# A change to a kernel

A Trainium2 kernel in raw Bass. Each change is traced through the code before it is run; then its result is given, and at the end why.

## The inputs

From the reference program:

~~~python
kernel_name = 'mk_flamingo_gated_d1_seqx_r4_1186a5'
~~~

The reference program's inputs, by name, type and shape:

~~~text
x: float32 [32, 256, 256]
ctx_2048: float32 [32, 77, 512]
g_xattn: float32 [1]
g_ffn: float32 [1]
L0_xattn_Wq: float32 [256, 1024]
L0_xattn_Wkv: float32 [512, 2048]
L0_xattn_null_kv: float32 [2, 64]
L0_xattn_Wout: float32 [1024, 256]
L0_xattn_ln_scale: float32 [256]
L0_xattn_ln_bias: float32 [256]
L0_ffn_Wr: float32 [256, 32]
L0_ffn_br: float32 [32]
L0_ffn_Wg_s: float32 [256, 128]
L0_ffn_bg_s: float32 [128]
L0_ffn_Wu_s: float32 [256, 128]
L0_ffn_bu_s: float32 [128]
L0_ffn_Wd_s: float32 [128, 256]
L0_ffn_bd_s: float32 [256]
L0_ffn_Wg: float32 [32, 256, 128]
L0_ffn_bg: float32 [32, 128]
L0_ffn_Wu: float32 [32, 256, 128]
L0_ffn_bu: float32 [32, 128]
L0_ffn_Wd: float32 [32, 128, 256]
L0_ffn_bd: float32 [32, 256]
~~~

## The kernel

This version passes the check below. Parts that the changes do not touch are left out, as marked.

~~~python
from collections import namedtuple
from contextlib import ExitStack
import concourse.bass as bass
from concourse import mybir
F32 = mybir.dt.float32
F32R = mybir.dt.float32r
I32 = mybir.dt.int32
U32 = mybir.dt.uint32
ACT = mybir.ActivationFunctionType
ALU = mybir.AluOpType
AX = mybir.AxisListType
P = 128
B, N, D = 32, 256, 256
M, CTX = 77, 512
J = M + 1
HEADS, DH = 16, 64
INNER = HEADS * DH
PAIRS = HEADS // 2
HP = PAIRS // 2
TT = N // P
DC, CC = D // P, CTX // P
T = B * N
SCALE = DH ** -0.5
LN_EPS, OUT_EPS = 1e-5, 1e-6
ROUTED, TOPK = 32, 8
I = 128
EW = 2 * DC * I + D
PACKED = EW + 2
LOWEST = -3.0e38
PAGE = 512
PQ = PAGE // P
PAGES = T * TOPK // PAGE + ROUTED
OPENED = PAGES - 1
FILLS = PAGES // 4
DENSE = T // PAGE
BATCHES = PAGE // N
ROUNDS = DENSE + OPENED
DEPTH = 4
XT = 3
OWNERS = (5, 6)
LATE = (15, 12, 13, 14)
EARLY = DENSE - len(LATE)
SUMMED_FIRST = range(BATCHES * min(LATE), BATCHES * max(LATE))
ONES = slice(3 * ROUTED, 3 * ROUTED + 2)
CG, CBLOCKS = 8, 2
CGROUPS = B // CG
CROWS = CG * M
CBATCHES = CG // CBLOCKS
CCOLS = CROWS // CBLOCKS
CTILES = -(-CROWS // P)
CRING = ["K00", "K01", "C4"] + [f"K0{i}" for i in range(2, PAIRS)] + [f"K1{i}" for i in range(PAIRS)] + [
    "V00", "V01", "V10", "V11", "C0", "V20", "V21", "C1", "V30", "V31", "C2", "V40", "V41", "C3"]
CBANK = 8
PIECE, STAGES = 1024, 4
COLS = PIECE // CC
CTURN = -(-len(CRING) // CBANK) * CBANK
KPART = 2
KSLOTS = 3
VSLOTS = 2
RING = ["X", "N2", "Oa", "T0a", "Ob", "T1a", "L", "Q0", "T1b", "Q1", "PV0a", "PV0b", "T2a", "R", "T3a", "Q2", "T3b", "Q3",
        "PV1a", "PV1b"]
BANK = {"X": 1, "N2": 2, "Oa": 3, "T0a": 0, "Ob": 3, "T1a": 1, "L": 2, "Q0": 0, "T1b": 1, "Q1": 2, "PV0a": 1, "PV0b": 0, "R": 3,
        "T2a": 2, "T3a": 1, "Q2": 0, "T3b": 3, "Q3": 2, "PV1a": 1, "PV1b": 0}
NBANK = 4
EVICTED = [n for n in RING if n[0] not in "OLR"]
UNITS = 2 * TT
REST = J - DH
BUFFERS = 3
FLIGHT = 4
ROUTE_AFTER = {"T1a": ["logits", "top", "mask"], "PV0b": ["placed"], "Q3": ["opened", "page", "moved", "slot"],
               "PV1a": ["key"], "PV1b": ["kept"]}
ROUTE = ["biased", "logits", "top", "without_top", "mask", "placed", "opened", "over", "page", "moved", "owner", "page_shift",
         "over_shift", "cursor", "grown", "slot", "key", "page_end", "top_key", "kept"]
WEIGH = ["divisor", "affinity", "picked", "total", "total_safe", "total_inv", "weight"]
Stores = namedtuple("Stores", "x1 weights scattered x2 x2_ahead shared_split stack_placed")
Kept = namedtuple("Kept", "index weight of_key weighed summed")
Programs = namedtuple("Programs", "sync gpsimd scalar vector tensor")
def runs(name, b):
    if name in ("N2", "L", "R"):
        return 2 <= b <= B + 1
    if name[0] == "O":
        return 1 <= b <= B
    return 0 <= b < B if name[0] in "TP" else -1 <= b < B - 1
def fills_by(b):
    return 0 if b < 0 else min(FILLS, 3 * (b + 1), 9 + 2 * (b - 2), 13 + (b - 4))
def nth(names, name, b):
    return (b + 1) * len(names) + (names.index(name) + 1)
def split_product(eng, out, left, right, start=True, stop=True):
# ... lines 89 to 94 stand in the diff
    return batch * len(WEIGH) + WEIGH.index(name) + 1
def iterations(step):
    for b in range(-2, B + 2):
        step(b, b % 2, b // 2)
def counted(names, semaphore):
    left_out = [0]
    def skip():
        left_out[0] += 1
    def signal(instruction):
        instruction.then_inc(semaphore, 1 + left_out[0])
        left_out[0] = 0
    return skip, signal
def context_phase(nc, ctx, dram, ident, wq, wo, x_rows, norm, opened_by):
    def sb(name, shape, dt=F32):
        return ctx.enter_context(nc.sbuf_tensor(name, shape, dt))
    def sem(name):
        return ctx.enter_context(nc.semaphore(name))
    wkv = [sb(f"wkv_{s}", [P, CC, 2 * INNER], F32R) for s in "hl"]
    stage = [sb(f"stage{i}", [P, PIECE]) for i in range(STAGES - 1)] + [opened_by]
    rows = sb("ctx_rows", [P, CTILES, CTX])
    ctxT = [sb(f"ctxT_{s}", [P, CC, CROWS], F32R) for s in "hl"]
    keys = [[sb(f"keys{i}_{s}", [P, CBATCHES, KPART, 2 * J], F32R) for s in "hl"] for i in range(KSLOTS)]
    null_k = sb("null_k", [P, 1])
    values = [sb(f"values{i}", [P, 2, INNER], F32R) for i in range(VSLOTS)]
    banks = [ctx.enter_context(nc.psum_tensor(f"bank{i}", [P, 512], F32)) for i in range(CBANK)]
    w_loaded = [sem(f"w_loaded{i}") for i in range(STAGES)]
    w_hi, w_lo, made = sem("w_hi"), sem("w_lo"), sem("made0")
    rows_loaded = [sem(f"ctx_rows_loaded{t}") for t in range(CTILES)]
    keys_stored = [sem(f"keys_stored{i}") for i in range(KSLOTS)]
    values_stored = [sem(f"values_stored{i}") for i in range(VSLOTS)]
    full, hi, lo = sem("full"), sem("hi"), sem("lo")
    null_loaded, keys_zeroed, null_hi = sem("null_loaded"), sem("keys_zeroed"), sem("null_hi")
    minus_half = sb("minus_half0", [P, 1])
    sums = [sb(f"tile_sums{i}", [P, TT, 6]) for i in range(BUFFERS)]
    tile_loaded = [sem(f"tile_loaded{i}") for i in range(BUFFERS)]
    tile_measured, moments_done, rstd_set = sem("tile_measured"), sem("moments_done"), sem("rstd_set")
    x_tiles = dram["x"].rearrange("b (t p) d -> b p t d", p=P)
    def x_slot(batch):
        return 1 + (batch - 1) % 2 if batch else 0
    def tile_sums(batch, t):
        return sums[x_slot(batch)][:, t, :]
    pieces = [(dram["Wkv"].rearrange("(c p) n -> p c n", p=P)[:, :, j:j + COLS], [w[:, :, j:j + COLS] for w in wkv], 1.0)
              for j in range(0, 2 * INNER, COLS)]
    pieces += [(dram["Wq"][c * P:(c + 1) * P, :], [w[:, c, :] for w in wq], SCALE) for c in range(DC)]
    of_piece = PIECE // D
    pieces += [(dram["Wout"].rearrange("(c p) n -> p c n", p=P)[:, q:q + of_piece, :], [w[:, q:q + of_piece, :] for w in wo], 1.0)
               for q in range(0, PAIRS, of_piece)]
    def staged(i):
        shape = pieces[i][1][0].shape
        s = stage[i % STAGES][:, :]
        return s.rearrange("p (c n) -> p c n", c=shape[1]) if len(shape) == 3 else s
    ctx_rows = dram["ctx"].rearrange("b m c -> (b m) c")
    keys_out = [dram[f"keys_{s}"].rearrange("b p f -> p b f") for s in "hl"]
    def size(t):
        return min(P, CROWS - t * P)
    def bank(name):
        return banks[CRING.index(name) % CBANK]
    def made_in(name, g):
        return g < CGROUPS - 1 if name in ("C0", "C1", "C2", "C3") else g >= 0
    def at(names, name, g):
        return (g + 1) * len(names) + names.index(name) + 1
    def key_unit(name, g):
        return PAIRS // KPART * (g * CBLOCKS + int(name[1])) + int(name[2]) // KPART
    halves = [(slice(0, DH), 0), (slice(DH, P), J)]
    def value_unit(name, g):
        return g * CTILES + int(name[1])
    with nc.Block() as block:
        @block.sync
        def _(sp):
            def load_rows(t, g):
                sp.dma_start(rows[0:size(t), t, :], ctx_rows[g * CROWS + t * P:g * CROWS + t * P + size(t), :]).then_inc(rows_loaded[t], 16)
            def load_x(batch):
                if batch >= 3:
                    sp.wait_ge(tile_measured, batch - 1)
# ... lines 169 to 186 left out
            def step(g):
                for name in CRING:
                    if not made_in(name, g):
                        continue
                    if name[0] == "K" and int(name[2]) % KPART == KPART - 1:
                        i, unit = int(name[1]), key_unit(name, g)
                        first = int(name[2]) // KPART * KPART * 2 * J
                        sp.wait_ge(lo, at(CRING, name, g))
                        for out, tile in zip(keys_out, keys[unit % KSLOTS]):
                            sp.dma_start(out[:, g * CG + i * CBATCHES:g * CG + (i + 1) * CBATCHES, first:first + KPART * 2 * J],
# ... lines 197 to 221 left out
            for i in range(KSLOTS):
                sp.wait_ge(keys_stored[i], 32 * len(range(i, CGROUPS * CBLOCKS * (PAIRS // KPART), KSLOTS)))
        @block.gpsimd
        def _(pool):
# ... lines 226 to 234 left out
            for g in range(CGROUPS):
# ... lines 236 to 242 left out
                pool.tensor_tensor(rstd, rstd, minus_half[:, 0:1].broadcast_to([P, CG * TT]), ALU.pow).then_inc(rstd_set, 1)
# ... lines 244 to 247 left out
        def _(act):
# ... lines 249 to 253 left out
            def step(g):
                for name in CRING:
# ... lines 256 to 260 left out
                    if name[0] == "K":
                        pair, unit = int(name[2]), key_unit(name, g)
                        if pair % KPART == 0 and unit >= KSLOTS:
                            act.wait_ge(keys_stored[unit % KSLOTS], 32 * (unit // KSLOTS))
                        for half, col in halves:
                            last = act.activation(keys[unit % KSLOTS][0][half, :, pair % KPART, col:col + M],
# ... lines 267 to 286 left out
            for slot in keys:
                for half, col in halves:
                    last = act.activation(slot[0][half, :, :, col + M], null_k[half, 0:1].unsqueeze(2).broadcast_to([DH, CBATCHES, KPART]), ACT.Copy)
# ... lines 290 to 296 left out
        def _(dve):
# ... lines 298 to 315 left out
            def step(g):
                for name in CRING:
# ... lines 318 to 332 left out
                    else:
                        t, half = int(name[1]), int(name[2])
                        high, low = (values[value_unit(name, g) % VSLOTS][0:size(t), part, half * 512:(half + 1) * 512] for part in range(2))
# ... lines 336 to 351 left out
            for slot in keys:
                for half, col in halves:
                    dve.tensor_tensor(slot[1][half, :, :, col + M], null_k[half, 0:1].unsqueeze(2).broadcast_to([DH, CBATCHES, KPART]),
# ... lines 355 to 361 left out
        def _(pe):
# ... lines 363 to 374 left out
            def step(g):
                for name in CRING:
# ... lines 377 to 387 left out
                    elif name[0] == "K":
# ... lines 389 to 393 left out
                        for c in range(CC):
                            last = split_product(pe, ps[:, 0:CCOLS], [w[:, c, col:col + P] for w in wkv],
                                                 [t[:, c, i * CCOLS:(i + 1) * CCOLS] for t in ctxT], c == 0, c == CC - 1)
                    else:
# ... lines 398 to 400 left out
                        for c in range(CC):
                            last = split_product(pe, ps[0:size(i), :], [t[:, c, i * P:i * P + size(i)] for t in ctxT],
                                                 [w[:, c, col:col + 512] for w in wkv], c == 0, c == CC - 1)
                    signal(last)
            pe.wait_ge(made, 2)
            for g in range(-1, CGROUPS):
                step(g)
def weight_views(w):
    return (w[:, 0:DC * I].rearrange("p (c i) -> p c i", c=DC), w[:, DC * I:2 * DC * I].rearrange("p (c i) -> p c i", c=DC),
            w[:, 2 * DC * I:EW])
def attention_phase(nc, ctx, across, dram, stores, ident, wq, wo, opened_by, rows, kept, ahead, norm):
    def sb(name, shape, dt=F32):
        return ctx.enter_context(nc.sbuf_tensor(name, shape, dt))
    def sem(name):
        return across.enter_context(nc.semaphore(name))
    scale_row = sb("scale_row", [P, D])
    bias_row = sb("bias_row", [P, D])
    gate = sb("gate", [P, 2])
    blank = sb("blank", [P, PQ, D])
    null_v = sb("null_v", [1, DH])
    null_rows = sb("null_rows", [1, 2, 2, DH], F32R)
    x_res = sb("x_res", [P, TT, D])
    outT = [sb(f"outT_{s}", [P, PAIRS, N], F32R) for s in "hl"]
    minus_max = [sb(f"minus_max{u}", [P, PAIRS]) for u in range(UNITS)]
    row_sum = [sb(f"row_sum{u}", [P, PAIRS]) for u in range(UNITS)]
    row_inv = [sb(f"row_inv{u}", [P, PAIRS]) for u in range(UNITS)]
    stats = [None, *(sb(f"stats{i}", [P, TT, 6]) for i in (1, 2))]
    mean_var = [None, *(sb(f"mean_var{i}", [P, TT, 2]) for i in (1, 2))]
    minus_half = sb("minus_half", [P, TT])
    eps_col = [None, *(sb(f"eps_col{i}", [P, TT]) for i in (1, 2))]
    minus_mean = sb("minus_mean", [P, TT])
    var_eps = [None, *(sb(f"var_eps{i}", [P, TT]) for i in (1, 2))]
    rstd = [None, *(sb(f"rstd{i}", [P, TT]) for i in (1, 2))]
    shift = sb("shift", [P, TT])
    z = sb("z", [P, TT, D])
    x1 = [sb(f"x1_{i}", [P, TT, D]) for i in range(2)]
    x2T = [sb(f"x2T_{s}", [P, DC, N], F32R) for s in "hl"]
    router = sb("router_raw", [P, DC, ROUTED])
    router_w = sb("router_split", [P, DC, 2, ROUTED], F32R)
    router_bias = sb("router_bias", [P, ROUTED])
    shared = sb("shared", [P, EW])
    bias_rows = sb("bias_rows", [3 * ROUTED, D])
    shared_row = sb("shared_row", [1, D])
    shared_row_split = [sb(f"shared_row_{s}", [1, D], F32R) for s in "hl"]
    before = sb("before", [P, P], F32R)
    every = sb("every", [P, P], F32R)
    triangle = sb("triangle", [P, P])
    gate2 = sb("gate2", [P, 2])
    logits = sb("logits", [P, TT, ROUTED])
    exp_logits = sb("exp_logits", [P, TT, ROUTED])
    divisor = sb("divisor", [P, TT, ROUTED])
    affinity = sb("affinity", [P, TT, ROUTED])
    picked = sb("picked", [P, TT, ROUTED])
    top = sb("top", [P, TT, TOPK])
    without_top = sb("without_top", [P, TT, ROUTED])
    mask = sb("mask", [P, TT, ROUTED], F32R)
    total = sb("total", [P, TT])
    total_safe = sb("total_safe", [P, TT])
    total_inv = sb("total_inv", [P, TT])
    ones = sb("ones", [P, ROUTED])
    cursor = sb("cursor", [P, ROUTED])
    page_end = sb("page_end", [P, ROUTED])
    placed_to = sb("placed_to", [P, TT + 1, ROUTED])
    placed, next_end = placed_to[:, 0:TT, :], placed_to[:, TT, :]
    opened = sb("opened", [P, ROUTED])
    page = [sb(f"page{i}", [P, ROUTED]) for i in range(2)]
    moved = sb("moved", [P, ROUTED])
    page_shift = sb("page_shift", [P, ROUTED])
    over = sb("over", [P, TT, ROUTED])
    over_shift = sb("over_shift", [P, TT, ROUTED])
    slot = sb("slot", [P, TT, ROUTED])
    key = sb("key", [P, TT, ROUTED])
    top_key = sb("top_key", [P, TT, TOPK])
    weight = [sb(f"weight{i}", [P, TT, ROUTED]) for i in range(BUFFERS)]
    kept_index, of_key = kept.index, kept.of_key
    grown = sb("grown", [P, ROUTED])
# ... lines 477 to 483 stand in the diff
    exps = [sb(f"exps{i}", [P, PAIRS, J]) for i in range(2)]
    probs = [sb(f"probs{i}", [P, PAIRS * J]) for i in range(2)]
    pT = [sb(f"pT_{s}", [P, HP + 1, N], F32R) for s in "hl"]
    sim = [ctx.enter_context(nc.psum_tensor(f"sim{i}", [P, 2, 512], F32)) for i in range(2)]
    ring = [ctx.enter_context(nc.psum_tensor(f"ring{i}", [P, 512], F32)) for i in range(NBANK)]
    const_loaded, zeroed, made = sem("const_loaded"), sem("zeroed"), sem("made")
    null_loaded, null_hi, null_lo, null_placed = sem("null_v_loaded"), sem("null_v_hi"), sem("null_v_lo"), sem("null_v_placed")
    gate_ready, rows_ready = sem("gate_ready"), sem("rows_ready")
    x_loaded, res_loaded = sem("x_loaded"), sem("res_loaded")
    keys_loaded = sem("keys_loaded")
    values_loaded = [sem(f"values_loaded{i}") for i in range(2)]
    x1_stored, weights_stored, scattered, x2_stored = stores.x1, stores.weights, stores.scattered, stores.x2
    x2_ahead, shared_row_ready, stack_placed = stores.x2_ahead, stores.shared_split, stores.stack_placed
    route_made, routing_set, blank_made = sem("route_made"), sem("routing_set"), sem("blank_made")
    filled = [sem(f"filled{i}") for i in range(FLIGHT)]
    ahead_loaded, shared_gated, shared_hi, stack_cleared = sem("ahead_loaded"), sem("shared_gated"), sem("shared_hi"), sem("stack_cleared")
    router_hi, router_lo, exp_logits_done = sem("router_hi"), sem("router_lo"), sem("exp_logits_done")
    ring_full, ring_hi, ring_lo = sem("ring_full"), sem("ring_hi"), sem("ring_lo")
    sim_full, max_done, exp_done = sem("sim_full"), sem("max_done"), sem("exp_done")
    inv_done, probs_ready = sem("inv_done"), sem("probs_ready")
    stats_done, aggregated, eps_done, rstd_done = (
        [None, *(sem(f"{n}{i}") for i in (1, 2))] for n in ("stats_done", "aggregated", "eps_done", "rstd_done"))
    negated, shift_done = sem("negated"), sem("shift_done")
    applied = [sem(f"applied{i}") for i in range(3)]
    biased, summed = sem("biased"), sem("summed")
    matched, weight_made = sem("matched"), sem("weight_made")
    x_tiles = dram["x"].rearrange("b (t p) d -> b p t d", p=P)
    x1_tiles = dram["x1"].rearrange("(b t p) d -> b p t d", t=TT, p=P)
    x2_cols = [dram[f"x2T_{s}"].rearrange("c p n -> p c n") for s in "hl"]
    weight_tiles = dram["weights"].rearrange("(b t p) e -> b p t e", t=TT, p=P)
    def main_values(batch, part, pair):
        return v_main[batch % 2][:, part, pair, :]
    def rest_values(batch, part, half, pair):
        return v_rest[batch % 2][0:PAIRS * REST, part, half, pair, :]
    def buffer(batch):
        return rows[batch % BUFFERS]
    def weights_by_key(batch):
        return weight[batch % BUFFERS][:, :, :].unsqueeze(2).broadcast_to([P, TT, TOPK, ROUTED])
    def bank_of(name, b):
        return BANK["R"] if b == B + 1 else BANK[name]
    def bank(name, b):
        return ring[bank_of(name, b)]
    def scores(u):
        return sim[u % 2][:, :, 0:4 * J].rearrange("p a (h j) -> p a h j", j=J)
    def destination(name, b):
        ps = bank(name, b)
        by_two = ps[:, :].rearrange("p (c n) -> p c n", c=2)
        if name in ("X", "N2"):
            return by_two, [t[:, :, :] for t in (xnT if name == "X" else x2T)]
        if name in ("T1b", "T3b"):
            return ps[0:PAIRS * REST, 0:N], [t[0:PAIRS * REST, HP, :] for t in pT]
        if name[0] == "T":
            tt = int(name[1]) % 2
            return ps[:, :].rearrange("p (h n) -> p h n", h=4), [t[:, 0:HP, tt * P:(tt + 1) * P] for t in pT]
        if name[0] == "Q":
            q = 2 * int(name[1])
            return by_two, [t[:, q:q + 2, :] for t in qT]
        q = HP * int(name[2]) + 2 * "ab".index(name[3])
# ... lines 542 to 549 stand in the diff
            by_head = of_batch.rearrange("m (a h d) -> m a h d", h=PAIRS, d=DH)
            main = v_main[batch % 2][:, :, :, :].rearrange("p s q d -> p (s q) d")
            rest = v_rest[batch % 2][:, :, :, :, :].rearrange("p s f q d -> p (s f) q d")
            for s in range(2):
                sp.dma_start(main[s * DH:(s + 1) * DH, :, s * DH:(s + 1) * DH].bitcast(F32),
                             by_pair[0:DH, :, s, :]).then_inc(values_loaded[batch % 2], 16)
            for head in range(PAIRS):
                col = head % 2 * DH
                sp.dma_start(rest[head * REST:(head + 1) * REST - 1, :, head // 2, col:col + DH].bitcast(F32),
                             by_head[DH:M, :, head, :]).then_inc(values_loaded[batch % 2], 16)
        def fill_pages(b, i):
            if not 0 <= b <= B - 1:
                return
            if b == 0:
                sp.wait_ge(blank_made, 1)
            else:
                sp.wait_ge(filled[i], 16 * b)
            pages = fills_by(b) - fills_by(b - 1)
            first = (FLIGHT * fills_by(b - 1) + i * pages) * PAGE
            sp.dma_start(dram["pages"][first:first + pages * PAGE, :].rearrange("(a p q) f -> p a q f", p=P, q=PQ),
                         blank[:, :, :].unsqueeze(1).broadcast_to([P, pages, PQ, D])).then_inc(filled[i], 16)
        sp.dma_start(null_v[:, :], dram["null_kv"][1:2, :]).then_inc(null_loaded, 16)
        load_keys(0)
        sp.dma_start(gate[:, 0:1], dram["g_xattn"].unsqueeze(0).broadcast_to([P, 1])).then_inc(const_loaded, 16)
        sp.dma_start(scale_row[:, :], dram["ln_scale"].unsqueeze(0).broadcast_to([P, D])).then_inc(const_loaded, 16)
        sp.dma_start(bias_row[:, :], dram["ln_bias"].unsqueeze(0).broadcast_to([P, D])).then_inc(const_loaded, 16)
        sp.dma_start(router[:, :, :], dram["Wr"].rearrange("(c p) e -> p c e", p=P)).then_inc(const_loaded, 16)
        sp.dma_start(router_bias[:, :], dram["br"].unsqueeze(0).broadcast_to([P, ROUTED])).then_inc(const_loaded, 16)
        sp.dma_start(gate2[:, 0:1], dram["g_ffn"].unsqueeze(0).broadcast_to([P, 1])).then_inc(const_loaded, 16)
        def load_ahead():
            for dst, name in zip(weight_views(shared), ("Wg_s", "Wu_s", "Wd_s")):
                src = dram[name] if name == "Wd_s" else dram[name].rearrange("(c p) i -> p c i", p=P)
                sp.dma_start(dst, src).then_inc(ahead_loaded, 16)
            for i in range(3):
                sp.dma_start(bias_rows[i * ROUTED:(i + 1) * ROUTED, :], dram["bd"]).then_inc(ahead_loaded, 16)
            sp.dma_start(shared_row[:, :], dram["bd_s"].unsqueeze(0)).then_inc(ahead_loaded, 16)
            with nc.allow_non_contiguous_dma(reason="two columns of 128 elements"):
                for i, name in enumerate(("bg_s", "bu_s")):
                    sp.dma_start(ahead["shared_bias"][:, i:i + 1], dram[name].unsqueeze(1)).then_inc(ahead_loaded, 16)
        def store_weights(batch):
            sp.wait_ge(weight_made, weighted("weight", batch))
            sp.dma_start(weight_tiles[batch], weight[batch % BUFFERS][:, :, :]).then_inc(weights_stored[batch % BUFFERS], 16)
        def place_shared_row():
            sp.wait_ge(shared_row_ready, 1)
            sp.wait_ge(stack_cleared, 1)
            for i, part in enumerate(shared_row_split):
                sp.dma_start(ahead["bias_stack"][3 * ROUTED + i:3 * ROUTED + i + 1, :].bitcast(F32), part[:, :].bitcast(F32)).then_inc(stack_placed, 16)
        def step(b, par, h):
            if b == B - 2:
                load_ahead()
            if b == B - 1:
                sp.wait_ge(ring_full, nth(RING, "Q3", B - 2))
                sp.wait_ge(x2_stored, 32 * (B - 3))
                for i, tile in enumerate(xT_ahead(wq)):
                    for cols, part in zip(x2_cols, tile):
                        sp.dma_start(part[:, :, :].bitcast(F32), cols[:, :, i * PAGE:(i + 1) * PAGE]).then_inc(x2_ahead, 16)
            if -1 <= b <= B - 3:
                sp.wait_ge(applied[0], b + 2)
                sp.dma_start(x_in[:, :, :], x_tiles[b + 2]).then_inc(x_loaded, 16)
            fill_pages(b, 0)
            if -1 <= b <= B - 2:
                if b == -1:
                    sp.wait_ge(zeroed, 1)
                elif b >= 1:
                    sp.wait_ge(ring_full, nth(RING, "PV1b", b - 1))
                load_values(b + 1)
            if b == -1:
                sp.wait_ge(null_lo, 1)
                for v in v_rest:
                    rest = v[:, :, :, :, :].rearrange("p s f q d -> p (s f) q d")
                    for head in range(PAIRS):
                        sp.dma_start(rest[(head + 1) * REST - 1:(head + 1) * REST, :, head // 2, head % 2 * DH:(head % 2 + 1) * DH].bitcast(F32),
                                     null_rows[:, :, :, :].rearrange("p s f d -> p (s f) d").bitcast(F32)).then_inc(null_placed, 16)
            fill_pages(b, 1)
# ... lines 624 to 626 left out
            if 2 <= b <= B + 1:
                sp.wait_ge(ring_lo, nth(EVICTED, "N2", b))
                for cols, part in zip(x2_cols, x2T):
                    sp.dma_start(cols[:, :, (b - 2) * N:(b - 1) * N], part[:, :, :].bitcast(F32)).then_inc(x2_stored, 16)
# ... lines 631 to 656 left out
    def gpsimd(pool, dense):
# ... lines 658 to 700 left out
        def step(b, par, h):
# ... lines 702 to 711 left out
            if 1 <= b <= B:
# ... lines 713 to 718 left out
                pool.tensor_tensor(x1[1 - par][:, :, :], x_res[:, :, :], bias_row[:, :].unsqueeze(1).broadcast_to([P, TT, D]),
# ... lines 720 to 751 left out
    def scalar(act, dense):
# ... lines 753 to 758 left out
        def exp(u, b, first=0, end=PAIRS):
# ... lines 760 to 766 left out
            if end == PAIRS:
# ... lines 768 to 797 left out
        def step(b, par, h):
            here = 0 <= b <= B - 1
            if b == -2:
                act.wait_ge(null_loaded, 16)
                act.activation(null_rows[:, 0, :, :], null_v[:, :].unsqueeze(1).broadcast_to([1, 2, DH]), ACT.Copy).then_inc(null_hi, 1)
# ... lines 803 to 811 left out
            for name in EVICTED:
# ... lines 813 to 820 left out
                if name == "T0a" and here:
                    exp(3, b, 0, PAIRS // 2)
                if name == "T1a" and here:
                    exp(3, b, PAIRS // 2, PAIRS)
# ... lines 825 to 842 left out
    def vector(dve, dense):
# ... lines 844 to 854 left out
        def normalise(u, b):
# ... lines 856 to 862 left out
            e, inv = exps[u % 2], row_inv[u][:, :].unsqueeze(2)
            main = probs[u % 2][:, 0:PAIRS * DH].rearrange("p (h j) -> p h j", j=DH)
            rest = probs[u % 2][:, PAIRS * DH:PAIRS * J].rearrange("p (h j) -> p h j", j=REST)
            dve.tensor_tensor(main, e[:, :, 0:DH], inv.broadcast_to([P, PAIRS, DH]), ALU.mult)
            dve.tensor_tensor(rest, e[:, :, DH:J], inv.broadcast_to([P, PAIRS, REST]), ALU.mult).then_inc(probs_ready, 1)
# ... lines 868 to 892 left out
        def each_tile(row):
            return row[:, :].unsqueeze(1).broadcast_to([P, TT, ROUTED])
        def made_by(step, b):
            dve.wait_ge(route_made, routed(step, b))
        def route(gap, b, par, h):
            if gap == "logits":
# ... lines 899 to 902 left out
                dve.tensor_tensor(logits[:, :, :], parts[:, 0], router_bias[:, :].unsqueeze(1).broadcast_to([P, TT, ROUTED]),
# ... lines 904 to 918 left out
            elif gap == "placed":
# ... lines 920 to 922 left out
                dve.tensor_tensor(placed_to[:, :, :], bank("R", b)[:, 0:(TT + 1) * ROUTED].rearrange("p (t e) -> p t e", e=ROUTED),
                                  cursor[:, :].unsqueeze(1).broadcast_to([P, TT + 1, ROUTED]), ALU.add).then_inc(route_made, 1)
# ... lines 925 to 976 left out
        def scale_weights(batch):
# ... lines 978 to 980 left out
            dve.scalar_tensor_tensor(out=weight[batch % BUFFERS][:, :, :], in0=picked[:, :, :], scalar=gate2[:, 1:2],
                                     in1=total_inv[:, :].unsqueeze(2).broadcast_to([P, TT, ROUTED]),
# ... lines 983 to 989 left out
        def match(batch):
# ... lines 991 to 993 left out
            dve.tensor_tensor(of_key[:, :, :, :], key[:, :, :].unsqueeze(2).broadcast_to([P, TT, TOPK, ROUTED]),
                              top_key[:, :, :].unsqueeze(3).broadcast_to([P, TT, TOPK, ROUTED]), ALU.is_equal).then_inc(matched, 1)
# ... lines 996 to 1013 left out
                              ahead["bias_stack"][low_rows, :].bitcast(F32), ALU.subtract)
            dve.tensor_tensor(shared_row_split[1][:, :], shared_row[:, :], shared_row_split[0][:, :].bitcast(F32),
                              ALU.subtract).then_inc(shared_row_ready, 1)
        def step(b, par, h):
            here, routes = 0 <= b <= B - 1, 2 <= b <= B + 1
            if b == -1:
                dve.wait_ge(null_hi, 1)
                dve.tensor_tensor(null_rows[:, 1, :, :], null_v[:, :].unsqueeze(1).broadcast_to([1, 2, DH]),
                                  null_rows[:, 0, :, :].bitcast(F32), ALU.subtract).then_inc(null_lo, 1)
            if b == 0:
                prepare()
            if here:
                maximum(1, b)
            if b >= 4:
                sum_weights(b - 4)
            if b >= 3:
                match(b - 3)
            if here:
                normalise(0, b)
            if b >= 3:
                pick_weights(b - 3)
            if here:
                maximum(2, b)
            if b >= 3:
                scale_weights(b - 3)
            if b == B + 1:
                weigh(b - 3)
                sum_weights(b - 3)
            if here:
                normalise(1, b)
                maximum(3, b)
            for name in EVICTED if b >= -1 else ():
                low(name, b)
                if name == "N2" and b == B:
                    split_shared()
                    next(dense)
                if name == "N2" and b == B + 1:
                    next(dense)
                if name == "T2a" and 1 <= b <= B:
                    residual(b, par)
                if name == "T3b" and 1 <= b <= B:
                    dve.wait_ge(summed, b)
                    statistics(2, lambda t: x1[1 - par][:, t, :], b - 1)
                if name == "T0a" and 1 <= b <= B:
                    dve.wait_ge(ring_full, nth(RING, "Ob", b))
                    statistics(1, lambda t: bank("Ob", b)[:, t * D:(t + 1) * D], b - 1)
                if name == "PV1a" and b <= B - 2:
                    maximum(0, b + 1)
                if name in ROUTE_AFTER and routes:
                    for part in ROUTE_AFTER[name]:
                        route(part, b, par, h)
                if (name == "T1a" and b >= B) or (name in ("T3a", "PV1b") and b == B):
                    next(dense)
                if name == "T1b" and here:
                    normalise(2, b)
                if name == "Q1" and here:
                    normalise(3, b)
                if name == "Q1" and 1 <= b <= B:
                    centre(b)
        iterations(step)
        match(B - 1)
        pick_weights(B - 1)
        scale_weights(B - 1)
        weigh(B - 1)
        sum_weights(B - 1)
        for _ in dense:
            pass
    def tensor(pe, dense):
        skip, signal = counted(RING, ring_full)
        def similarity(u, b):
            n = UNITS * b + u
            pe.wait_ge(ring_lo, nth(EVICTED, "Q3", b - 1))
            pe.wait_ge(keys_loaded, 32 * (b + 1))
            if n >= 2:
                pe.wait_ge(exp_done, n - 1)
# ... lines 1089 to 1096 stand in the diff
                last = split_product(pe, out, left, right, start=k == 0, stop=k == len(products) - 1)
            return last
        def free(name, b):
            i, at = RING.index(name) - 1, b
            while at >= -1:
                if i < 0:
                    i, at = i + len(RING), at - 1
                elif bank_of(RING[i], at) == bank_of(name, b) and runs(RING[i], at):
                    held = RING[i]
                    if held[0] == "O":
                        pe.wait_ge(applied[1], at)
                    elif held == "L":
                        pe.wait_ge(route_made, routed("logits", at))
                    elif held == "R":
                        pe.wait_ge(route_made, routed("placed", at))
                    else:
                        pe.wait_ge(ring_lo, nth(EVICTED, held, at))
                    return
                else:
                    i -= 1
        def output(name, b, par, h):
            if not runs(name, b):
                return skip()
            if name != "Ob":
                free(name, b)
            ps = bank(name, b)
            if name == "X":
                pe.wait_ge(applied[0], b + 2)
                for c in range(DC):
                    for t in range(TT):
                        last = pe.transpose(ps[:, c * N + t * P:c * N + (t + 1) * P], xn[:, t, c * P:(c + 1) * P], ident[:, :])
            elif name in ("T1b", "T3b"):
                first = int(name[1]) - 1
                pe.wait_ge(probs_ready, UNITS * b + first + 2)
                for tt in range(TT):
                    last = pe.transpose(ps[0:PAIRS * REST, tt * P:(tt + 1) * P], probs[tt][:, PAIRS * DH:PAIRS * J], ident[:, :])
            elif name[0] == "T":
                u = int(name[1])
                pe.wait_ge(probs_ready, UNITS * b + u + 1)
                for i in range(HP):
                    last = pe.transpose(ps[:, i * P:(i + 1) * P], probs[u % 2][:, i * P:(i + 1) * P], ident[:, :])
            elif name[0] == "Q":
                pe.wait_ge(ring_lo, nth(EVICTED, "X", b))
                for i in range(2):
                    col = (2 * int(name[1]) + i) * P
                    last = accumulate(ps[:, i * N:(i + 1) * N],
                                      [([w[:, c, col:col + P] for w in wq], [t[:, c, :] for t in xnT]) for c in range(DC)])
            elif name[0] == "P":
                half = int(name[2])
                pe.wait_ge(values_loaded[par], 16 * (2 + PAIRS) * (h + 1))
                if b == 0:
                    pe.wait_ge(null_placed, 32 * PAIRS)
                pairs = [2 * "ab".index(name[3]) + i for i in range(2)]
                pe.wait_ge(ring_lo, nth(EVICTED, f"T{2 * half + 1}a", b))
                for i, pair in enumerate(pairs):
                    split_product(pe, ps[:, i * N:(i + 1) * N], [main_values(b, part, HP * half + pair) for part in range(2)],
                                  [t[:, pair, :] for t in pT], start=i == 0, stop=False)
                pe.wait_ge(ring_lo, nth(EVICTED, f"T{2 * half + 1}b", b))
                for i, pair in enumerate(pairs):
                    last = split_product(pe, ps[:, i * N:(i + 1) * N], [rest_values(b, part, half, pair) for part in range(2)],
                                         [t[0:PAIRS * REST, HP, :] for t in pT], start=False, stop=i == 1)
            elif name[0] == "O":
                pe.wait_ge(ring_lo, nth(EVICTED, "PV1b", b - 1))
                t = "ab".index(name[1])
                last = accumulate(ps[:, t * D:(t + 1) * D],
                                  [([o[:, q, t * P:(t + 1) * P] for o in outT], [w[:, q, :] for w in wo]) for q in range(PAIRS)])
            elif name == "L":
                if b == 2:
                    pe.wait_ge(router_lo, 1)
                pe.wait_ge(ring_lo, nth(EVICTED, "N2", b))
                for t in range(TT):
                    out = ps[:, 2 * t * ROUTED:2 * (t + 1) * ROUTED]
                    for c in range(DC):
                        pe.matmul(out, x2T[0][:, c, t * P:(t + 1) * P], router_w[:, c, :, :].rearrange("p a e -> p (a e)"),
# ... lines 1171 to 1214 left out
def expert_phase(nc, ctx, across, dram, stores, ident, opened_by, kept, ahead, wq):
    def sb(name, shape, dt=F32):
        return ctx.enter_context(nc.sbuf_tensor(name, shape, dt))
    def sem(name):
        return across.enter_context(nc.semaphore(name))
# ... lines 1220 to 1222 left out
    w_split = [[sb(f"w{i}_{s}", [P, EW], F32R) for s in "hl"] for i in range(DEPTH)]
# ... lines 1224 to 1234 left out
    xT += [[sb(f"xT{i}_{s}", [P, DC, PAGE], F32R) for s in "hl"] for i in range(early, XT)]
    weightT = [sb(f"weightT{i}", [P, PAGE], F32R) for i in range(DEPTH)]
    act_gate = [sb(f"act_gate{i}", [P, PAGE]) for i in range(2)]
    hid = [[sb(f"hid{i}_{s}", [P, PAGE], F32R) for s in "hl"] for i in range(2)]
# ... lines 1239 to 1241 left out
    hidden = [pair[1] for pair in gu]
# ... lines 1243 to 1262 left out
    x2_cols = [dram[f"x2T_{s}"].rearrange("c p n -> p c n") for s in "hl"]
# ... lines 1264 to 1275 left out
    left = range(B - BATCHES, B)
# ... lines 1277 to 1301 left out
    def rounds(step, first=0):
# ... lines 1303 to 1312 left out
    def sync(sp):
        def load_x2(turn, s):
# ... lines 1315 to 1318 left out
            for cols, part in zip(x2_cols, xT[n % XT]):
                sp.dma_start(part[:, :, :].bitcast(F32), cols[:, :, tokens * PAGE:(tokens + 1) * PAGE]).then_inc(xT_loaded[n % XT], 16)
# ... lines 1321 to 1375 left out
        def step(turn, s, batch=None):
# ... lines 1377 to 1400 left out
            if n == EARLY + OPENED + 1:
                store_out(left[0] - 1, 0)
# ... lines 1403 to 1405 left out
            elif s == 1:
                if batch < left[0]:
                    load_dense(batch, 1)
                if not is_zero(batch) and batch < left[0]:
                    store_out(batch - 1, 0)
            elif s == 3:
                if batch + 1 < left[0]:
# ... lines 1413 to 1423 left out
        for batch in left:
            for t in range(TT):
                load_dense(batch, t)
        store_out(left[0] - 1, 1)
        load_x1((ROUNDS - 1) // DEPTH, (ROUNDS - 1) % DEPTH)
        for t in range(TT):
            store_out(left[0], t)
# ... lines 1431 to 1441 left out
        for batch in range(B):
# ... lines 1443 to 1478 left out
        def step(turn, s, batch=None):
# ... lines 1480 to 1504 left out
    def vector(dve):
# ... lines 1506 to 1518 left out
        def spread(n):
            dve.wait_ge(weights_loaded[n % DEPTH], 16 * (n // DEPTH + 1))
            w = weights[n % DEPTH]
            dve.tensor_copy(w[:, :, ROUTED:3 * ROUTED].rearrange("p q (a e) -> p q a e", a=2),
                            w[:, :, 0:ROUTED].unsqueeze(2).broadcast_to([P, PQ, 2, ROUTED])).then_inc(weights_spread, 1)
# ... lines 1524 to 1535 left out
        def add_weighted(batch, t, k):
            part, before = parts[slot(batch, t)], (TOPK - 1) * (batch * TT + t)
# ... lines 1538 to 1547 left out
            out, done = (part[:, TOPK, :], added) if k < TOPK - 1 else (out_rows[t][:, :], combined[t])
            dve.scalar_tensor_tensor(out=out, in0=part[:, k, :], scalar=kept.weight[:, at:at + 1], in1=part[:, TOPK, :],
# ... lines 1550 to 1553 left out
        def sum_next(batch, s, i):
# ... lines 1555 to 1557 left out
            if s >= 2:
                if batch < left[0]:
# ... lines 1560 to 1562 left out
        def find_owners(i):
# ... lines 1564 to 1566 left out
            dve.scalar_tensor_tensor(out=hit[:, :].rearrange("p (b e) -> p b e", b=B),
                                     in0=opened_by[:, :].rearrange("p (b e) -> p b e", b=B), scalar=page_no[:, i:i + 1],
                                     in1=expert_no[:, :].unsqueeze(1).broadcast_to([P, B, ROUTED]),
# ... lines 1570 to 1572 left out
        def step(turn, s, batch=None):
# ... lines 1574 to 1602 left out
            if n == OWNERS[1]:
                dve.wait_ge(owner_found, 2)
                dve.tensor_copy(owner_wide[:, :, :], owner_sum[:, :].unsqueeze(2).broadcast_to([P, 2, P])).then_inc(owner_spread, 1)
# ... lines 1606 to 1613 left out
        for t in range(TT):
            sum_tile(left[0], t)
# ... lines 1616 to 1618 left out
    def tensor(pe):
# ... lines 1620 to 1638 left out
        def gate_up(turn, s):
# ... lines 1640 to 1652 left out
            for part, done in ((0, gate_full), (1, up_full)):
                for c in range(DC):
                    col = (part * DC + c) * I
                    last = split_product(pe, gu[s % 2][part][:, :], [t[:, col:col + I] for t in w],
                                         [t[:, c, :] for t in xT[n % XT]], start=c == 0, stop=c == DC - 1)
                last.then_inc(done, 1)
        def down(turn, s):
# ... lines 1660 to 1671 left out
            for q in range(PQ):
                cols = slice(q * P, (q + 1) * P)
                last = split_product(pe, yps[:, q, :], [h[:, cols] for h in hid[s % 2]], [t[:, 2 * DC * I:EW] for t in w],
# ... lines 1675 to 1679 left out
        def step(turn, s, batch=None):
# ... lines 1681 to 1699 left out
def layer(nc, dram):
    with ExitStack() as across:
        def sb(name, shape, dt=F32):
            return across.enter_context(nc.sbuf_tensor(name, shape, dt))
# ... lines 1704 to 1707 left out
        ahead = {"shared_split": [sb(f"shared_{s}", [P, EW], F32R) for s in "hl"],
                 "shared_bias": sb("shared_bias", [P, 2]),
                 "bias_stack": sb("bias_stack", [P, D], F32R)}
        norm = {"moments": sb("moments", [P, B * TT, 2]), "rstd": sb("x_rstd", [P, B * TT]), "shift": sb("x_shift", [P, B * TT]),
                "ready": across.enter_context(nc.semaphore("x_norm_ready"))}
        ident = sb("ident", [P, P])
        def sems(name, count):
            return [across.enter_context(nc.semaphore(f"{name}{i}")) for i in range(count)]
        stores = Stores(sems("x1_stored", 2), sems("weights_stored", BUFFERS), sems("scattered", BUFFERS), *sems("x2_stored", 1),
                        *sems("x2_ahead", 1), *sems("shared_split", 1), *sems("stack_placed", 1))
        wq = [sb(f"wq_{s}", [P, DC, INNER], F32R) for s in "hl"]
        with ExitStack() as weights:
            wo = [weights.enter_context(nc.sbuf_tensor(f"wo_{s}", [P, PAIRS, D], F32R)) for s in "hl"]
# ... lines 1721 to 1745 left out
def kernel(**inputs):
# ... lines 1747 to 1750 left out
    arrays, dram = {}, {}
# ... lines 1752 to 1756 left out
    for name, array in arrays.items():
        dram[name[3:]] = nc.dram_tensor(name, array.shape, F32, kind="ExternalInput").ap()
    dram["out"] = nc.dram_tensor("out_dram", (B, N, D), F32, kind="ExternalOutput").ap()
    dram["x1"] = nc.dram_tensor("x1_dram", (T, D), F32, kind="Internal").ap()
    for part in "hl":
        dram[f"keys_{part}"] = nc.dram_tensor(f"keys_{part}_dram", (B, P, PAIRS * 2 * J), F32, kind="Internal").ap()
        dram[f"x2T_{part}"] = nc.dram_tensor(f"x2T_{part}_dram", (DC, P, T), F32, kind="Internal").ap()
    dram["values"] = nc.dram_tensor("values_dram", (B * M, 2 * INNER), F32, kind="Internal").ap()
    dram["weights"] = nc.dram_tensor("weights_dram", (T, ROUTED), F32, kind="Internal").ap()
    dram["pages"] = nc.dram_tensor("pages_dram", (PAGES * PAGE, D), F32, kind="Internal").ap()
    dram["dense"] = nc.dram_tensor("dense_dram", (T, D), F32, kind="Internal").ap()
    dram["results"] = nc.dram_tensor("results_dram", (PAGES * PAGE, D), F32, kind="Internal").ap()
    layer(nc, dram)
    return run_bass_kernel_spmd(nc, [arrays], core_ids=[0]).results[0]["out_dram"]
~~~

## The check

Each version is built for the chip and then run in the instruction-level simulator with its race detector on. The run must end, and the outputs must be finite and agree with the reference within bounds. A version can fail by a data race, a semaphore race, a deadlock, NaN or inf, wrong values, a read of memory that it has not written, or a refusal by the build. The simulator fills memory that was never written with NaN and refuses most reads of bytes that still belong to an earlier tile. The race detector takes semaphore waits and drains, with what follows from them, as order. Queue order serves between TensorE's matmuls and transposes, except in the row-tile case below; on another engine it does not order a compute instruction's write after an earlier compute instruction's read, whatever the distance. It also counts as data races, when nothing orders them, two engines on one PSUM bank and 32-partition quadrant, reads included; two matmuls from different row tiles of one tiling mode into one bank and quadrant; and two Pool instructions in which different Q7 cores both read or both write the same 16 partitions, the cores being counted from each operand's start partition. A wait on an engine's compute instruction covers its earlier compute instructions. Most reads of SBUF or PSUM bytes last written under another tensor's name are refused, padding included.

## Change 1, to the kernel above

~~~diff
--- before.py
+++ after.py
@@ -89,6 +89,10 @@
     eng.matmul(out, left[0], right[0], start=start, stop=False)
     eng.matmul(out, left[1], right[0], start=False, stop=False)
     return eng.matmul(out, left[0], right[1], start=False, stop=stop)
+def paired_product(eng, out, left, right):
+    both = out.unsqueeze(1).broadcast_to([out.shape[0], 2, out.shape[1]])
+    eng.matmul(out, left[1], right[:, 0, :], start=True, stop=False)
+    return eng.matmul(both, left[0], right, start=False, stop=True)
 def routed(name, b):
     return (b - 2) * len(ROUTE) + ROUTE.index(name) + 1
 def weighted(name, batch):
@@ -477,7 +481,7 @@
     x_in = sb("x_in", [P, TT, D])
     xn = sb("xn", [P, TT, D])
     xnT = [sb(f"xnT_{s}", [P, DC, N], F32R) for s in "hl"]
-    kT = [sb(f"kT_{s}", [P, PAIRS, 2 * J], F32R) for s in "hl"]
+    kT = sb("kT", [P, 2, PAIRS, 2 * J], F32R)
     v_main = [sb(f"v_main{i}", [P, 2, PAIRS, P], F32R) for i in range(2)]
     v_rest = [sb(f"v_rest{i}", [P, 2, 2, HP, P], F32R) for i in range(2)]
     qT = [sb(f"qT_{s}", [P, PAIRS, N], F32R) for s in "hl"]
@@ -542,8 +546,8 @@
         return by_two, [t[:, q:q + 2, :] for t in outT]
     def sync(sp, dense):
         def load_keys(batch):
-            for part, name in zip(kT, ("keys_h", "keys_l")):
-                sp.dma_start(part[:, :, :].rearrange("p q j -> p (q j)").bitcast(F32), dram[name][batch]).then_inc(keys_loaded, 16)
+            for part, name in enumerate(("keys_h", "keys_l")):
+                sp.dma_start(kT[:, part, :, :].rearrange("p q j -> p (q j)").bitcast(F32), dram[name][batch]).then_inc(keys_loaded, 16)
         def load_values(batch):
             of_batch = dram["values"][batch * M:(batch + 1) * M, :]
             by_pair = of_batch.rearrange("m (a s d) -> m a s d", s=2, d=DH)
@@ -1089,8 +1093,8 @@
             tt, half = u % 2, u // 2
             for i in range(HP):
                 pair = half * HP + i
-                last = split_product(pe, sim[u % 2][:, i // 2, (i % 2) * 2 * J:(i % 2 + 1) * 2 * J],
-                                     [t[:, pair, tt * P:(tt + 1) * P] for t in qT], [t[:, pair, :] for t in kT])
+                last = paired_product(pe, sim[u % 2][:, i // 2, (i % 2) * 2 * J:(i % 2 + 1) * 2 * J],
+                                      [t[:, pair, tt * P:(tt + 1) * P] for t in qT], kT[:, :, pair, :])
             last.then_inc(sim_full, 1)
         def accumulate(out, products):
             for k, (left, right) in enumerate(products):
~~~

### Trace

1. The hunks in the diff's order.
- Hunk 1 adds `paired_product`: two matmuls, the second with an output made by `out.unsqueeze(1).broadcast_to(...)`.
- Hunk 2 turns the two `kT_h`, `kT_l` tensors into one SBUF tensor `kT` of shape [128, 2, 8, 156], F32R.
- Hunk 3 rewrites `load_keys`, with destination `kT[:, part, :, :]`, semaphore `keys_loaded`, two DMAs of +16.
- Hunk 4 rewrites the `similarity` product into `sim[u % 2]`, PSUM, and keeps `last.then_inc(sim_full, 1)`.

2. SBUF space and layout. J = 78, so 2J = 156. Each old tensor held 8 * 156 * 4 = 4992 bytes per partition. The new one holds 2 * 4992 = 9984 bytes, the same total. Part 0 covers bytes 0..4991 and part 1 covers 4992..9983. Both starts are multiples of 4, so element alignment holds. There is no growth to sum.

3. The loads. `kT[:, part, :, :].rearrange("p q j -> p (q j)")` has q step 156 and j step 1, so it merges into one run of 1248 elements. The source `dram[name][batch]` is [128, 1248]. Shapes agree, and the partition comes from dim 0 alone. `enumerate(("keys_h", "keys_l"))` gives part 0 the high half and part 1 the low half. The bitcast to F32 on the destination is kept, so no cast is asked of the SP queue.

4. Do the reads still wait for both loads? For b = 0 the wait is `keys_loaded >= 32`, for b = 1 it is 64, for b = 31 it is 1024. Each batch still adds 16 + 16. A full total of 32(b+1) covers every increment of the batches loaded so far, provided the next `load_keys` waits for the readers. The call for later batches is in lines left out (624 to 626 are a likely place). The diff leaves it unchanged, and any wait there on `sim_full` or `ring_full` still means that both matmuls of every pair have ended. Matmuls complete in program order, and the increment stays on the last one.

5. Do other users of `kT` index it as a list? The printed users are `load_keys` and `similarity`, and both are changed. `kT` is local to `attention_phase`; its omitted lines cannot be checked here. `destination` names xnT, x2T, pT, qT and outT only.

6. Operands of the new matmuls, with u = 0, i = 0, b = 0. `out` is `sim[0][:, 0, 0:156]`, shape [128, 156]. `left` is [qT_h[:, 0, 0:128], qT_l[:, 0, 0:128]]. `right` is `kT[:, :, 0, :]`, shape [128, 2, 156] with steps 1248 and 1. The first matmul takes `left[1]` and `right[:, 0, :]`, that is q_low * k_high, 156 columns. The second takes `left[0]` and both halves, 312 columns, below the limit of 512. Its output is [128, 2, 156] with steps 0 and 1, so the moving and output shapes match. For u = 3, i = 3: pair = 7, `sim[1][:, 1, 156:312]`, bytes 624..1247 of its bank. The output stays inside one bank, as one matmul must. All operands remain F32R into F32 PSUM.

7. The algebra. `split_product` forms high*high, low*high and high*low. The new pair forms low*high first, then high*high and high*low into the same columns. The terms are the same three; only the order of fp32 addition differs. That is rounding, unless the duplicated output loses a term.

8. The written-bits. The first matmul has `start=True`. The Trainium skill, in the PSUM page, says `first_mm` clears the bits of the whole 2 KiB bank over the written quadrants, then overwrites and sets the bits of its columns. It names all 156 columns and M = 128, so all four quadrants. When the second matmul begins, every bit it meets is set. Column 0 of the high half adds onto low*high, and column 0 of the low half, 156 columns later in the stream, adds again. No element of the second matmul should overwrite.
If the broadcast matmul had carried `start=True`, its repeated columns would have been doubtful; here the start is on the plain one.

9. Neighbours in the bank. Pairs i = 0 and i = 1 share bank `i // 2` = 0. The i = 1 start clears the bits of columns 0..155 as well, but group i = 0 has finished and only its data are read later. The same holds for i = 2 and 3 in bank 1. Nothing accumulates again onto a cleared group.

10. Can a repeated destination lose an addition? The DMA page of the Trainium skill warns that a DMA whose destination names an element more than once may lose accumulate-adds. That concerns SDMA read-modify-write, not the PE port. For a matmul the PSUM page's rule is per output element: with the bit set, "accumulate the current instruction output element to the destination PSUM element", with results streaming column by column. By that rule both visits add. The Trainium skill does not give a measured case with a step of 0 in a matmul output, nor a rule that forbids it. A simulator that gathers the old values once and stores once would keep only low*high + high*low, and the scores would lose their main term. This place stays open by documentation, with the element rule in favour.

11. Races. The two writes to a column lie in one instruction on one engine, and the two matmuls are TensorE instructions with full 128-row operands, so no second row tile appears. The reader of `sim` waits on `sim_full`, incremented by the second matmul, which covers the earlier one. Reuse is held by `pe.wait_ge(exp_done, n - 1)`: for n = 2 that is 1, so unit 0's exp is done before sim[0] is rewritten. The count of `sim_full` remains one per unit, so no wait changes and no deadlock follows.

12. Uninitialised bytes. `kT[:, :, pair, :]` covers 2 * 156 elements per pair, all inside the two loaded runs. The null columns at 77 and 155 come from the keys tiles in the context phase, as before. No byte outside the DMA destinations is read, and the whole tensor is written under the name `kT`.

13. Weighing. Layout, loads, semaphores, bank use and reuse close. The riskiest access is the zero-step output `both`. It is carried by `eng.matmul(out, left[1], right[:, 0, :], start=True, stop=False)`, which sets every bit first so that both visits add. Should the repeated columns not accumulate, the result would be wrong values, and a builder rule against such an output would be a refusal; neither follows from the printed lines. The forecast is a pass, with real doubt on that one point.

Verdict before the run: it passes the check (chance of passing: 60 in 100).

### Result

The version was refused by the build.

~~~text
AssertionError: Matmult output 0 (sim0): the access pattern [[1024, 128], [0, 2], [1, 156]] ([step, count] pairs, steps in elements) names some elements more than once. No semaphore wait can go between two writes of one instruction, and bass does not define which of them stays (an accumulating DMA loses additions). Name each element once, or split the instruction into several, each waiting for the one before to complete.
  line 102, in iterations: step(b, b % 2, b // 2)
  line 1197, in step: similarity(0, b)
  line 1096, in similarity: last = paired_product(pe, sim[u % 2][:, i // 2, (i % 2) * 2 * J:(i % 2 + 1) * 2 * J],
  line 95, in paired_product: return eng.matmul(both, left[0], right, start=False, stop=True)
~~~

## Why change 1 failed

Another version passed the same check. Against the failing version:

~~~diff
--- before.py
+++ after.py
@@ -86,13 +86,9 @@
 def nth(names, name, b):
     return (b + 1) * len(names) + (names.index(name) + 1)
 def split_product(eng, out, left, right, start=True, stop=True):
-    eng.matmul(out, left[0], right[0], start=start, stop=False)
-    eng.matmul(out, left[1], right[0], start=False, stop=False)
+    eng.matmul(out, left[1], right[0], start=start, stop=False)
+    eng.matmul(out, left[0], right[0], start=False, stop=False)
     return eng.matmul(out, left[0], right[1], start=False, stop=stop)
-def paired_product(eng, out, left, right):
-    both = out.unsqueeze(1).broadcast_to([out.shape[0], 2, out.shape[1]])
-    eng.matmul(out, left[1], right[:, 0, :], start=True, stop=False)
-    return eng.matmul(both, left[0], right, start=False, stop=True)
 def routed(name, b):
     return (b - 2) * len(ROUTE) + ROUTE.index(name) + 1
 def weighted(name, batch):
@@ -481,7 +477,7 @@
     x_in = sb("x_in", [P, TT, D])
     xn = sb("xn", [P, TT, D])
     xnT = [sb(f"xnT_{s}", [P, DC, N], F32R) for s in "hl"]
-    kT = sb("kT", [P, 2, PAIRS, 2 * J], F32R)
+    kT = [sb(f"kT_{s}", [P, PAIRS, 2 * J], F32R) for s in "hl"]
     v_main = [sb(f"v_main{i}", [P, 2, PAIRS, P], F32R) for i in range(2)]
     v_rest = [sb(f"v_rest{i}", [P, 2, 2, HP, P], F32R) for i in range(2)]
     qT = [sb(f"qT_{s}", [P, PAIRS, N], F32R) for s in "hl"]
@@ -546,8 +542,8 @@
         return by_two, [t[:, q:q + 2, :] for t in outT]
     def sync(sp, dense):
         def load_keys(batch):
-            for part, name in enumerate(("keys_h", "keys_l")):
-                sp.dma_start(kT[:, part, :, :].rearrange("p q j -> p (q j)").bitcast(F32), dram[name][batch]).then_inc(keys_loaded, 16)
+            for part, name in zip(kT, ("keys_h", "keys_l")):
+                sp.dma_start(part[:, :, :].rearrange("p q j -> p (q j)").bitcast(F32), dram[name][batch]).then_inc(keys_loaded, 16)
         def load_values(batch):
             of_batch = dram["values"][batch * M:(batch + 1) * M, :]
             by_pair = of_batch.rearrange("m (a s d) -> m a s d", s=2, d=DH)
@@ -1093,8 +1089,8 @@
             tt, half = u % 2, u // 2
             for i in range(HP):
                 pair = half * HP + i
-                last = paired_product(pe, sim[u % 2][:, i // 2, (i % 2) * 2 * J:(i % 2 + 1) * 2 * J],
-                                      [t[:, pair, tt * P:(tt + 1) * P] for t in qT], kT[:, :, pair, :])
+                last = split_product(pe, sim[u % 2][:, i // 2, (i % 2) * 2 * J:(i % 2 + 1) * 2 * J],
+                                     [t[:, pair, tt * P:(tt + 1) * P] for t in qT], [t[:, pair, :] for t in kT])
             last.then_inc(sim_full, 1)
         def accumulate(out, products):
             for k, (left, right) in enumerate(products):
~~~

The fault is the output operand of the second matmul in `paired_product`. `both = out.unsqueeze(1).broadcast_to([out.shape[0], 2, out.shape[1]])` inserts a dimension of step 0 and count 2. With `out` = `sim[u % 2][:, i // 2, (i % 2) * 2 * J:(i % 2 + 1) * 2 * J]` and J = 78, the pattern is [[1024, 128], [0, 2], [1, 156]]: a row of `sim0` is 2 * 512 = 1024 elements, and 2J = 156. The instruction therefore names 312 elements per partition but only 156 distinct ones, each twice. The builder asserts on this while it traces `similarity(0, b)`. The deciding rule comes from the message: each element of an output must be named once, since no semaphore wait can go between two writes of one instruction.

The repair deletes `paired_product` and its call, so the three products go out as three matmuls, each with an output that names each element once. That removes the cause and does not merely silence the check. The return of `kT` to two tensors goes with it; the message names only the output, so the merged layout is not shown to be at fault (not run alone). The swap of the first two matmuls in `split_product` is a reordering of the sum and does not bear on the refusal.

On a chip. The build refuses this version, so no program exists and nothing reaches a chip.

The trace in hindsight. Step 10 found the right operand and then left it open: "nor a rule that forbids it", "with the element rule in favour". Step 13 turned that into a forecast of a pass. The assumption was that the PSUM page's sentence on accumulation, which describes an output element meeting its written bit, also licenses one instruction to visit the same element twice. Step 8 relied on the same assumption when it said that the column "adds again".

The evidence was in the one line `both = out.unsqueeze(1).broadcast_to(...)`: a broadcast used as a destination. Step 10 cited the DMA page's warning about a destination that names an element more than once and set it aside as a matter of SDMA only. The reason given there, that no semaphore wait can go between two writes of one DMA, holds just as well for two writes of one instruction, and the message uses it in those words. Step 6 checked shape, column count and bank of the output but not whether its elements are distinct. Step 11 noted that two writes to a column lie in one instruction and took that as safe, although it is just what the message objects to. The remaining steps, on loads, bytes and semaphore totals, are not contradicted by the result.

To carry over. When a change puts `broadcast_to` or any step of 0 on an instruction's output, count the distinct elements against the elements written; if they differ, the build refuses the instruction, even for a matmul meant to accumulate into them.
